# A change to a kernel

A Trainium2 kernel in Tile for eight cores. Each change is traced through the code before it is run; then its result is given, and at the end why.

## The reference

~~~python
import numpy as np
import jax
import jax.numpy as jnp
def _softmax(x, axis=-1):
    return jax.nn.softmax(x, axis=axis)
def _gelu(x):
    return jax.nn.gelu(x, approximate=True)
def _silu(x):
    return jax.nn.silu(x)
def _sigmoid(x):
    return jax.nn.sigmoid(x)
def _layernorm(x, axis=-1, eps=1e-05):
    m = jnp.mean(x, axis=axis, keepdims=True)
    v = jnp.var(x, axis=axis, keepdims=True)
    return (x - m) / jnp.sqrt(v + eps)
def _scatter_add(tgt, idx, src, axis=0):
    return tgt.at[idx].add(src)
def _segment_sum(src, seg, n):
    return jax.ops.segment_sum(src, seg, n)
kernel_name = 'mk_vit_tower_d1_tok_img2048_r4_a6f3b7'
def setup_float32(seed: int=0):
    np.random.seed(seed)
    _w = jnp.asarray
    def _rec_inputs():
        import jax
        import jax.numpy as jnp
        _rk = jax.random.key(0)
        x = -0.00286756 + 0.998052 * jax.random.normal(jax.random.fold_in(_rk, 1), (16, 192, 64, 2), jnp.float32)
        return x
    x = _rec_inputs()
    def _L0_tok_setup():
        import jax, jax.numpy as jnp
        import numpy as np
        H = 192
        N = 64
        CH = 1
        NSSM = 192
        L_VAL = 512
        key = jax.random.key(0)
        k_dt, k_C = jax.random.split(key, 2)
        log_dt = np.log(0.001) + jax.random.uniform(k_dt, (H,), dtype=jnp.float32) * (np.log(0.1) - np.log(0.001))
        B_ri = jnp.concatenate([jnp.ones((NSSM, N, 1), jnp.float32), jnp.zeros((NSSM, N, 1), jnp.float32)], axis=-1)
        inv_A_real = jnp.full((NSSM, N), np.log(0.5), dtype=jnp.float32)
        A_imag = jnp.tile(np.pi * jnp.arange(N, dtype=jnp.float32)[None, :], (NSSM, 1))
        C_ri = jax.random.normal(k_C, (CH, H, N, 2), dtype=jnp.float32)
        return {'log_dt': log_dt, 'B_ri': B_ri, 'inv_A_real': inv_A_real, 'A_imag': A_imag, 'C_ri': C_ri, 'L': L_VAL}
    _L0_tok_all = _L0_tok_setup()
    _L0_tok_in = {k: v for k, v in _L0_tok_all.items() if k in ('log_dt', 'B_ri', 'inv_A_real', 'A_imag')}
    del _L0_tok_all
    def _L0_attn_setup():
        import jax, jax.numpy as jnp
        import numpy as np
        B, S, HID = (1, 1024, 512)
        NH, NKV, D = (16, 4, 128)
        QPG = NH // NKV
        GROUP = (QPG + 2) * D
        TOTAL = NKV * GROUP
        key = jax.random.key(0)
        k0, k1, k2 = jax.random.split(key, 3)
        x = jax.random.normal(k0, (B, S, HID), dtype=jnp.float32)
        weight_qkv = jax.random.normal(k1, (TOTAL, HID), dtype=jnp.float32) * 0.02
        weight_proj = jax.random.normal(k2, (HID, NH * D), dtype=jnp.float32) * 0.02
        return {'x': x, 'weight_qkv': weight_qkv, 'weight_proj': weight_proj}
    _L0_attn_all = _L0_attn_setup()
    _L0_attn_in = {k: v for k, v in _L0_attn_all.items() if k in ('weight_qkv', 'weight_proj')}
    del _L0_attn_all
    def _L0_ffn_setup():
        import jax, jax.numpy as jnp
        import numpy as np
        TOP_K = 8
        key = jax.random.key(0)
        k1, k2, k3 = jax.random.split(key, 3)
        B, S, H, E = (4, 1024, 512, 64)
        hidden_states = jax.random.normal(k1, (B, S, H), dtype=jnp.float32)
        router_weight = jax.random.normal(k2, (E, H), dtype=jnp.float32)
        router_bias = jnp.zeros((E,), dtype=jnp.float32)
        expert_bias = jax.random.normal(k3, (E, H), dtype=jnp.float32) * 0.1
        return {'hidden_states': hidden_states, 'router_weight': router_weight, 'router_bias': router_bias, 'expert_bias': expert_bias}
    _L0_ffn_all = _L0_ffn_setup()
    _L0_ffn_in = {k: v for k, v in _L0_ffn_all.items() if k in ('router_weight', 'router_bias', 'expert_bias')}
    del _L0_ffn_all
    return {'x': x, 'L0_tok_log_dt': _L0_tok_in['log_dt'], 'L0_tok_B_ri': _L0_tok_in['B_ri'], 'L0_tok_inv_A_real': _L0_tok_in['inv_A_real'], 'L0_tok_A_imag': _L0_tok_in['A_imag'], 'L0_attn_weight_qkv': _L0_attn_in['weight_qkv'], 'L0_attn_weight_proj': _L0_attn_in['weight_proj'], 'L0_ffn_router_weight': _L0_ffn_in['router_weight'], 'L0_ffn_router_bias': _L0_ffn_in['router_bias'], 'L0_ffn_expert_bias': _L0_ffn_in['expert_bias']}
def reference_float32(x, L0_tok_log_dt, L0_tok_B_ri, L0_tok_inv_A_real, L0_tok_A_imag, L0_attn_weight_qkv, L0_attn_weight_proj, L0_ffn_router_weight, L0_ffn_router_bias, L0_ffn_expert_bias):
    import jax
    import jax.numpy as jnp
    def _L0_tok_ref(log_dt, B_ri, inv_A_real, A_imag, C_ri, L):
        import jax, jax.numpy as jnp
        import numpy as np
        H = 192
        N = 64
        CH = 1
        NSSM = 192
        L_VAL = 512
        dt = jnp.exp(log_dt)
        A = -jnp.exp(inv_A_real) + 1j * A_imag
        rep = H // A.shape[0]
        A = jnp.tile(A, (rep, 1))
        B = B_ri[..., 0] + 1j * B_ri[..., 1]
        B = jnp.tile(B, (rep, 1))[None]
        C = C_ri[..., 0] + 1j * C_ri[..., 1]
        C = (B[:, None, :, :] * C).reshape(-1, H, N)
        dtA = A * dt[:, None]
        C = C * (jnp.exp(dtA) - 1.0) / A
        ell = jnp.arange(L, dtype=jnp.float32)
        V = jnp.exp(dtA[:, :, None] * ell)
        K = 2.0 * jnp.einsum('chn,hnl->chl', C, V).real
        return K.astype(jnp.float32)
    def _L0_attn_ref(x, weight_qkv, weight_proj):
        import jax, jax.numpy as jnp
        import numpy as np
        B, S, HID = (1, 1024, 512)
        NH, NKV, D = (16, 4, 128)
        QPG = NH // NKV
        GROUP = (QPG + 2) * D
        TOTAL = NKV * GROUP
        b, s, _ = x.shape
        qkv = jnp.einsum('bsh,ph->bsp', x, weight_qkv).reshape(b, s, NKV, GROUP)
        q = qkv[..., :QPG * D].reshape(b, s, NKV, QPG, D)
        k = qkv[..., QPG * D:(QPG + 1) * D]
        v = qkv[..., (QPG + 1) * D:]
        scale = 1.0 / jnp.sqrt(jnp.float32(D))
        scores = jnp.einsum('bsgqd,btgd->bgqst', q, k) * scale
        causal = jnp.tril(jnp.ones((s, s), dtype=bool))
        scores = jnp.where(causal, scores, jnp.finfo(scores.dtype).min)
        attn = jax.nn.softmax(scores, axis=-1)
        out = jnp.einsum('bgqst,btgd->bsgqd', attn, v)
        out = out.reshape(b, s, NH * D)
        return jnp.einsum('bse,he->bsh', out, weight_proj)
    def _L0_ffn_ref(hidden_states, router_weight, router_bias, expert_bias):
        import jax, jax.numpy as jnp
        import numpy as np
        TOP_K = 8
        B, S, H = hidden_states.shape
        flat = hidden_states.reshape(B * S, H)
        logits = jnp.einsum('th,eh->te', flat, router_weight) + router_bias
        scores = jax.nn.softmax(logits, axis=-1)
        topk_w, topk_idx = jax.lax.top_k(scores, TOP_K)
        gathered_bias = expert_bias[topk_idx]
        out = flat * jnp.sum(topk_w, axis=-1, keepdims=True) + jnp.einsum('tk,tkh->th', topk_w, gathered_bias)
        return out.reshape(B, S, H)
    h = _L0_tok_ref(L0_tok_log_dt, L0_tok_B_ri, L0_tok_inv_A_real, L0_tok_A_imag, x, 512)
    h = h + _L0_attn_ref(_layernorm(h, axis=-1), L0_attn_weight_qkv, L0_attn_weight_proj)
    h = h + _L0_ffn_ref(_layernorm(h, axis=-1), L0_ffn_router_weight, L0_ffn_router_bias, L0_ffn_expert_bias)
    return h
_drawn_inputs = setup_float32
def setup_float32(seed=0):
    import zlib
    import numpy as np
    out = dict(_drawn_inputs(seed))
    spreads = {'L0_tok_inv_A_real': (-0.6931471824645996, 0.2), 'L0_ffn_router_bias': (0.0, 2.0)}
    factors = {}
    for name, (base, spread) in spreads.items():
        noise = np.random.default_rng([zlib.crc32(name.encode()), seed]).standard_normal(out[name].shape)
        drawn = base * np.exp(spread * noise) if base else spread * noise
        out[name] = jnp.asarray(drawn.astype(out[name].dtype))
    for name, factor in factors.items():
        out[name] = (out[name] * factor).astype(out[name].dtype)
    return out
def setup_inputs():
    return {k: jnp.asarray(v).astype(jnp.bfloat16) for k, v in setup_float32(0).items()}
def reference(**inputs):
    out = reference_float32(**{k: v.astype(jnp.float32) for k, v in inputs.items()})
    return jax.tree.map(lambda v: v.astype(jnp.bfloat16), out)
~~~

## The kernel

This version passes the check below.

~~~python
import math
from contextlib import ExitStack
import ml_dtypes
import numpy as np
from concourse import mybir
from concourse.kernels.custom_comms.mesh import tile_mesh_alltoall_device, tile_mesh_allgather_device
F32 = mybir.dt.float32
I32 = mybir.dt.int32
I16 = mybir.dt.int16
BF16 = mybir.dt.bfloat16
ACT = mybir.ActivationFunctionType
ALU = mybir.AluOpType
AX = mybir.AxisListType
NCORE = 8
B, H, N, L = 16, 192, 64, 512
HL = H // NCORE
CB = B // NCORE
TOK = CB * H
NA = L // 128
NH, NKV, D = 16, 4, 128
E_ = 64
GROUPS = [list(range(8))]
TWO_PI = 2.0 * math.pi
SIN_SCALE = TWO_PI * (1.0 - 1e-6) / 65536.0
NEG = -1.0e30
EPS = 1e-5
def input_shard_spec():
    ax = ("core_a", "core_b", "hbm")
    return {
        "x": (None, ax, None, None),
        "L0_tok_log_dt": (ax,),
        "L0_tok_B_ri": (ax, None, None),
        "L0_tok_inv_A_real": (ax, None),
        "L0_tok_A_imag": (ax, None),
        "L0_attn_weight_qkv": (ax, None),
        "L0_attn_weight_proj": (None, ax),
    }
NW = HL * 128
NG = 2 * HL * NA
B1, B0 = 8, 16
HM = 16
NM = HM * (B1 + B0)
ND = (HL - HM) * 128
KF, KR = 100, 56
MAGIC = 12582912.0
MAGIC_TURN = MAGIC * 65536.0
def _tables():
    bf = ml_dtypes.bfloat16
    df = np.zeros((KF, NW + NG), np.float32)
    dr = np.zeros((KR, NM + NG + ND), np.float32)
    for h in range(HL):
        for piece in range(3):
            row = 32 * piece + h
            df[row, h * 128 : (h + 1) * 128] = np.arange(128) - 64
            for g in range(2):
                o = g * HL * NA + h * NA
                df[row, NW + o : NW + o + NA] = 128.0 * np.arange(NA) + 64
        for piece in range(2):
            row = 32 * piece + h
            if h < HM:
                dr[row, h * B1 : (h + 1) * B1] = B0 * np.arange(B1)
                o = HM * B1 + h * B0
                dr[row, o : o + B0] = np.arange(B0)
            else:
                o = NM + NG + (h - HM) * 128
                dr[row, o : o + 128] = np.arange(128)
            for g in range(2):
                o = g * HL * NA + h * NA
                dr[row, NM + o : NM + o + NA] = 128.0 * np.arange(NA)
    df[96, :NW] = 1.0
    df[97, NW : NW + HL * NA] = 1.0
    df[98, NW + HL * NA :] = 1.0
    df[99, :NW] = 1.0
    off = np.zeros((128, 128), np.float32)
    q = 16384.0
    off[96, :64] = q
    off[97, :64], off[97, 64:] = q, 2 * q
    off[98, :64], off[98, 64:] = 2 * q, -q
    off[99] = MAGIC
    ident = np.eye(128, dtype=np.float32)
    i = np.arange(128)
    mask0 = np.where(i[None, :] <= i[:, None], 0.0, NEG)
    mask1 = np.where(np.arange(64)[None, :] <= (i % 64)[:, None], 0.0, NEG)
    consts = np.concatenate([ident, off, mask0, mask1], axis=1)
    return df.astype(bf), dr.astype(bf), consts.astype(bf)
def kernel(tc, ins, outs):
    nc = tc.nc
    out = outs[0]
    df_np, dr_np, consts_np = _tables()
    df_d = nc.inline_tensor(df_np)
    dr_d = nc.inline_tensor(dr_np)
    consts_d = nc.inline_tensor(consts_np)
    x, log_dt, B_ri = ins["x"], ins["L0_tok_log_dt"], ins["L0_tok_B_ri"]
    invA, A_im = ins["L0_tok_inv_A_real"], ins["L0_tok_A_imag"]
    wqkv, wproj = ins["L0_attn_weight_qkv"], ins["L0_attn_weight_proj"]
    wr, rb, eb = ins["L0_ffn_router_weight"], ins["L0_ffn_router_bias"], ins["L0_ffn_expert_bias"]
    V, G, A, T = nc.vector, nc.gpsimd, nc.scalar, nc.tensor
    with ExitStack() as st:
        const = st.enter_context(tc.tile_pool(name="const", bufs=1))
        big = st.enter_context(tc.tile_pool(name="big", bufs=1))
        psum = st.enter_context(tc.psum_pool(name="psum", bufs=1))
        ssm_cm = tc.tile_pool(name="ssm", bufs=1)
        ssm = ssm_cm.__enter__()
        def ps(shape, dt, tag, name):
            return psum.tile(shape, dt, tag=tag, bufs=2, name=name)
        par = ssm.tile([HL, 4, 2, N], BF16, name="par")
        ldt_b = ssm.tile([HL, 1], BF16, name="ldt_b")
        bri = ssm.tile([HL, N, 2], BF16, name="bri")
        cst = const.tile([128, 448], BF16, name="cst")
        df = ssm.tile([KF, NW + NG], BF16, name="df")
        dr = ssm.tile([KR, NM + NG + ND], BF16, name="dr")
        xin = ssm.tile([128, 3, N, 2], BF16, name="xin")
        wq_nat = ssm.tile([128, 3, 512], BF16, name="wq_nat")
        wp_nat = const.tile([128, 4, 256], BF16, name="wp_nat")
        wr_nat = const.tile([E_, 512], BF16, name="wr_nat")
        rb_t = const.tile([1, E_], BF16, name="rb_t")
        eb_t = const.tile([E_, 512], BF16, name="eb_t")
        nc.sync.dma_start(out=par[:, 0], in_=A_im[:, :].unsqueeze(1).broadcast_to([HL, 2, N]))
        A.dma_start(out=ldt_b[:], in_=log_dt[:].unsqueeze(1))
        nc.sync.dma_start(out=par[:, 1], in_=invA[:, :].unsqueeze(1).broadcast_to([HL, 2, N]))
        A.dma_start(out=cst[:], in_=consts_d[:, :])
        nc.sync.dma_start(out=dr[:], in_=dr_d[:, :])
        A.dma_start(out=bri[:], in_=B_ri[:, :, :])
        nc.sync.dma_start(out=wq_nat[:], in_=wqkv[:, :].rearrange("(j p) f -> p j f", p=128))
        nc.sync.dma_start(out=df[:], in_=df_d[:, :])
        nc.sync.dma_start(
            out=xin[:].rearrange("p j n r -> p j (n r)"),
            in_=x[:, :, :, :].rearrange("c h n r -> (c h) (n r)").rearrange("(j p) f -> p j f", p=128),
        )
        nc.sync.dma_start(out=wp_nat[:], in_=wproj[:, :].rearrange("(m p) e -> p m e", p=128))
        nc.sync.dma_start(out=wr_nat[:], in_=wr[:, :])
        nc.sync.dma_start(out=rb_t[:], in_=rb[:].unsqueeze(0))
        nc.sync.dma_start(out=eb_t[:], in_=eb[:, :])
        ident = cst[:, 0:128]
        mask0 = cst[:, 256:384]
        mask1 = cst[:, 384:448]
        epst = const.tile([128, 1], F32, name="epst")
        G.memset(epst[:], EPS)
        lr = ssm.tile([KR, 128], BF16, name="lr")
        G.memset(lr[:], 0.0)
        onesd = const.tile([128, 128], BF16, name="onesd")
        G.memset(onesd[:], 1.0 / L)
        ones = const.tile([1, 128], BF16, name="ones")
        G.memset(ones[:], 1.0)
        pb = []
        for i in range(2):
            t = const.tile([128, 4, CB, 64], BF16, name=f"pb{i}")
            G.memset(t[:], 0.0)
            pb.append(t)
        order = tc.manual_schedule(
            engines={mybir.EngineType.PE, mybir.EngineType.DVE, mybir.EngineType.Activation}
        )
        order.__enter__()
        warm = ssm.tile([1, 1], F32, name="warm")
        A.activation(warm[:], epst[0:1], ACT.Exp)
        P2 = [HL, 2 * N]
        dt = ssm.tile([HL, 1], F32, name="dt")
        A.activation(dt[:], ldt_b[:], ACT.Exp)
        eA = ssm.tile(P2, F32, name="eA")
        A.activation(eA[:], par[:, 1].rearrange("h d n -> h (d n)"), ACT.Exp)
        ldx = ssm.tile(P2, BF16, name="ldx")
        V.tensor_copy(ldx[:], ldt_b[:].broadcast_to(P2))
        lf = ssm.tile([128, 128], BF16, name="lf")
        V.tensor_copy(lf[:], cst[:, 128:256])
        f, fr, re = (ssm.tile(P2, F32, name=n) for n in ("f", "fr", "re"))
        V.tensor_scalar(re[:], eA[:], dt[:], -1.0, op0=ALU.mult, op1=ALU.mult)
        V.tensor_scalar(f[:], par[:, 0].rearrange("h d n -> h (d n)"), dt[:], 65536.0 / TWO_PI, op0=ALU.mult, op1=ALU.mult)
        rrem = ssm.tile(P2, F32, name="rrem")
        G.tensor_copy(lr[0:HL], re[:])
        G.tensor_tensor(rrem[:], re[:], lr[0:HL], op=ALU.subtract)
        G.tensor_copy(lr[32 : 32 + HL], rrem[:])
        V.tensor_scalar(fr[:], f[:], MAGIC_TURN, MAGIC_TURN, op0=ALU.add, op1=ALU.subtract)
        V.tensor_tensor(fr[:], f[:], fr[:], op=ALU.subtract)
        rem = fr
        for piece in range(3):
            view = lf[32 * piece : 32 * piece + HL, :]
            V.tensor_copy(view, rem[:])
            if piece < 2:
                nxt = ssm.tile(P2, F32, name=f"rem{piece}")
                V.tensor_tensor(nxt[:], rem[:], view, op=ALU.subtract)
                rem = nxt
        for r in range(2):
            G.tensor_copy(par[:, 2 + r], bri[:, :, r].unsqueeze(1).broadcast_to([HL, 2, N]))
        prT = ps([128, 5, HL], BF16, "o", "prT")
        T.transpose(prT[:, 4], ldx[:], ident[:HL, :HL])
        for j in (1, 0, 2, 3):
            T.transpose(prT[:, j], par[:, j].rearrange("h d n -> h (d n)"), ident[:HL, :HL])
        def small(name, k=1, dtp=F32):
            return ssm.tile([128, k, HL] if k > 1 else [128, HL], dtp, name=name)
        dtT, eAT, pT = small("dtT"), small("eAT"), small("pT", 3)
        A.activation(dtT[:], prT[:, 4], ACT.Exp)
        A.activation(eAT[:], prT[:, 1], ACT.Exp)
        V.tensor_copy(pT[:, 0], prT[:, 0])
        V.tensor_copy(pT[:, 1:3], prT[:, 2:4])
        aimT, bT = pT[:, 0], pT[:, 1:3]
        yi = small("yi", 2, I32)
        reT = small("reT")
        V.tensor_tensor(reT[:], eAT[:], dtT[:], op=ALU.mult)
        V.scalar_tensor_tensor(yi[:, 0], aimT, 65536.0 / TWO_PI, dtT[:], op0=ALU.mult, op1=ALU.mult)
        V.scalar_tensor_tensor(yi[:, 1], aimT, 32768.0 / TWO_PI, dtT[:], op0=ALU.mult, op1=ALU.mult)
        th = small("th")
        A.activation(th[:], reT[:], ACT.Tanh, scale=-0.5)
        den, a2 = small("den"), small("a2")
        G.tensor_tensor(den[:], eAT[:], eAT[:], op=ALU.mult)
        G.tensor_tensor(a2[:], aimT, aimT, op=ALU.mult)
        G.tensor_tensor(den[:], den[:], a2[:], op=ALU.add)
        mm = ssm.tile([128, NM], F32, name="mm")
        gmag = ssm.tile([128, NG], F32, name="gmag")
        mag = ssm.tile([128, HL, B1, B0], BF16, name="mag")
        magf = mag[:].rearrange("p h b c -> p (h b c)")
        for o, n, dst in (
            (0, NM, mm[:]),
            (NM, NG, gmag[:]),
            (NM + NG, 512, magf[:, HM * 128 : HM * 128 + 512]),
            (NM + NG + 512, 512, magf[:, HM * 128 + 512 :]),
        ):
            pr = ps([128, 512], F32, "q", "pr")
            T.matmul(pr[:, :n], lr[:], dr[:, o : o + n], start=True, stop=True)
            A.activation(dst, pr[:, :n], ACT.Exp)
        m1 = mm[:, 0 : HM * B1].rearrange("p (h b) -> p h b", h=HM)
        m0 = mm[:, HM * B1 :].rearrange("p (h b) -> p h b", h=HM)
        for i in range(4):
            hs = slice(4 * i, 4 * i + 4)
            G.tensor_tensor(
                mag[:, hs],
                m1[:, hs].unsqueeze(3).broadcast_to([128, 4, B1, B0]),
                m0[:, hs].unsqueeze(2).broadcast_to([128, 4, B1, B0]),
                op=ALU.mult,
            )
        def low16(ap):
            return ap.bitcast(I16)[..., ::2]
        sn = ssm.tile([128, NW], BF16, name="sn")
        wst = ssm.tile([128, NW], BF16, name="wst")
        def phase(o, n):
            pf = ps([128, 512], F32, "s", "pf")
            T.matmul(pf[:, :n], lf[0:KF, :], df[:, o : o + n], start=True, stop=True)
            return pf
        def sine(i):
            pf = phase(i * 512, 512)
            A.activation(sn[:, i * 512 : (i + 1) * 512], low16(pf[:]), ACT.Sin, scale=SIN_SCALE)
        def weight(i):
            s = slice(i * 512, (i + 1) * 512)
            V.tensor_tensor(wst[:, s], magf[:, s], sn[:, s], op=ALU.mult)
        pfg = phase(NW, NG)
        ti = ssm.tile([128, NG], I32, name="ti")
        V.tensor_copy(ti[:], pfg[:, :NG])
        A.preload_act_table(ACT.Sin)
        syh = small("syh", 2)
        A.activation(
            syh[:].rearrange("p k h -> p (k h)"),
            low16(yi[:].rearrange("p k h -> p (k h)")),
            ACT.Sin,
            scale=SIN_SCALE,
        )
        gsin = ssm.tile([128, NG], F32, name="gsin")
        A.activation(gsin[:], low16(ti[:]), ACT.Sin, scale=SIN_SCALE)
        sine(0)
        wq_mine = ssm.tile([128, NA, 384], BF16, name="wq_mine")
        for half in range(2):
            tp = ps([128, 2, 512], BF16, "t", "tp")
            for k in range(2):
                for j in range(3):
                    a = half * 2 + k
                    T.transpose(tp[:, k, j * 128 : (j + 1) * 128], wq_nat[:, j, a * 128 : (a + 1) * 128], ident)
            V.tensor_copy(wq_mine[:, half * 2 : half * 2 + 2], tp[:, :, 0:384])
        wqT = big.tile([128, NCORE, NA, 384], BF16, name="wqT")
        tile_mesh_allgather_device(
            tc,
            wqT[:].rearrange("p r a e -> p r (a e)"),
            wq_mine[:].rearrange("p a e -> p (a e)"),
            "R p f -> S p R f",
            replica_groups=GROUPS,
        )
        sine(1)
        cT = []
        for r in range(2):
            ct = ps([128, 3, 128], BF16, "o", "ct")
            for j in range(3):
                dup = ssm.tile([128, 2, N], BF16, tag="dup", bufs=3, name="dup")
                G.tensor_copy(dup[:], xin[:, j, :, r].unsqueeze(1).broadcast_to([128, 2, N]))
                T.transpose(ct[:, j, :], dup[:].rearrange("p d n -> p (d n)"), ident)
            cs = ssm.tile([128, B, HL], BF16, name=f"cs{r}")
            A.copy(cs[:].rearrange("p c h -> p (c h)"), ct[:].rearrange("p j q -> p (j q)"))
            cT.append(cs)
        for i in range(2, 6):
            sine(i)
        A.preload_act_table_set("natural_log_exp_and_others")
        p, s2, t0 = small("p"), small("s2"), small("t0")
        sy, sh = syh[:, 0], syh[:, 1]
        V.tensor_scalar(p[:], th[:], 1.0, None, op0=ALU.add)
        V.scalar_tensor_tensor(den[:], th[:], 1.0, den[:], op0=ALU.subtract, op1=ALU.mult)
        V.reciprocal(den[:], den[:])
        def b2(ap):
            return ap.unsqueeze(1).broadcast_to([128, 2, HL])
        e1 = small("e1", 2)
        ma, mb, pp, bb, qq = small("ma", 2), small("mb", 2), small("pp", 2), small("bb", 2), small("qq", 2)
        V.scalar_tensor_tensor(bb[:], bT, 2.0, b2(den[:]), op0=ALU.mult, op1=ALU.mult)
        V.scalar_tensor_tensor(s2[:], sh, 2.0, sh, op0=ALU.mult, op1=ALU.mult)
        V.tensor_tensor(e1[:, 1], p[:], sy, op=ALU.mult)
        V.tensor_tensor(t0[:], s2[:], p[:], op=ALU.mult)
        gs = ssm.tile([128, 2, HL, NA], F32, name="gs")
        V.tensor_tensor(gs[:].rearrange("p g h a -> p (g h a)"), gmag[:], gsin[:], op=ALU.mult)
        V.scalar_tensor_tensor(e1[:, 0], th[:], 2.0, t0[:], op0=ALU.mult, op1=ALU.subtract)
        V.tensor_tensor(ma[:], e1[:], b2(eAT[:]), op=ALU.mult)
        V.tensor_tensor(mb[:], e1[:], b2(aimT), op=ALU.mult)
        V.tensor_tensor(pp[:, 0], ma[:, 0], mb[:, 1], op=ALU.subtract)
        V.tensor_tensor(pp[:, 1], mb[:, 0], ma[:, 1], op=ALU.add)
        V.tensor_tensor(ma[:], pp[:], b2(bb[:, 0]), op=ALU.mult)
        V.tensor_tensor(mb[:], pp[:], b2(bb[:, 1]), op=ALU.mult)
        V.tensor_tensor(qq[:, 0], ma[:, 0], mb[:, 1], op=ALU.subtract)
        V.tensor_tensor(qq[:, 1], mb[:, 0], ma[:, 1], op=ALU.add)
        xr = ssm.tile([128, 2, HL, NA], F32, name="xr")
        xi = ssm.tile([128, 2, HL, NA], F32, name="xi")
        g12 = ssm.tile([128, 2, HL, NA], F32, name="g12")
        for dst, k in ((xr, 0), (xi, 1)):
            V.tensor_tensor(
                dst[:],
                gs[:],
                qq[:, k].unsqueeze(1).unsqueeze(3).broadcast_to([128, 2, HL, NA]),
                op=ALU.mult,
            )
        V.tensor_tensor(g12[:, 0], xr[:, 0], xi[:, 1], op=ALU.add)
        V.tensor_tensor(g12[:, 1], xr[:, 1], xi[:, 0], op=ALU.subtract)
        u = ssm.tile([128, 2, HL, NA, B], BF16, name="u")
        def outer(eng, hg, r):
            hs = slice(hg * 8, hg * 8 + 8)
            cv = cT[r][:, :, hs].rearrange("p c h -> p h c").unsqueeze(2).broadcast_to([128, 8, NA, B])
            gv = g12[:, r, hs].unsqueeze(3).broadcast_to([128, 8, NA, B])
            eng.tensor_tensor(u[:, r, hs], cv, gv, op=ALU.mult)
        snd_h = big.tile([128, B, NA, HL], BF16, name="snd_h")
        snd_x = big.tile([128, B, NA, HL], BF16, name="snd_x")
        sq = ssm.tile([128, 3, B, NA, 8], BF16, name="sq")
        def ssm_heads(hg):
            kp = ps([128, 8, NA, B], F32, "o", "kp")
            for h8 in range(8):
                h = hg * 8 + h8
                for r in range(2):
                    T.matmul(
                        kp[:, h8].rearrange("p a c -> p (a c)"),
                        wst[:, h * 128 : (h + 1) * 128],
                        u[:, r, h].rearrange("p a c -> p (a c)"),
                        start=r == 0,
                        stop=r == 1,
                    )
            hv = snd_h[:, :, :, hg * 8 : hg * 8 + 8]
            A.copy(hv.rearrange("p c a h -> p a c h"), kp[:].rearrange("p h a c -> p a c h"))
            V.tensor_tensor(sq[:, hg], hv, hv, op=ALU.mult)
            return hv
        def norm_stats(hg, hv):
            stt = ps([128, 2, B, 8], F32, "q", "stt")
            for k, src in enumerate((hv, sq[:, hg])):
                for a in range(NA):
                    T.matmul(stt[:, k], onesd[:], src[:, :, a], start=a == 0, stop=a == NA - 1)
            m2, mub, var, rstd = (
                ssm.tile([128, B, 8], d, tag=n, bufs=2, name=n) for n, d in (("m2", F32), ("mub", BF16), ("var", F32), ("rstd", BF16))
            )
            A.activation(m2[:], stt[:, 0], ACT.Square)
            V.tensor_copy(mub[:], stt[:, 0])
            V.tensor_tensor(var[:], stt[:, 1], m2[:], op=ALU.subtract)
            A.activation(var[:], var[:], ACT.Ln, bias=epst[:])
            A.activation(rstd[:], var[:], ACT.Exp, scale=-0.5)
            xv = snd_x[:, :, :, hg * 8 : hg * 8 + 8]
            V.tensor_tensor(xv, hv, mub[:].unsqueeze(2).broadcast_to([128, B, NA, 8]), op=ALU.subtract)
            return xv, rstd
        def normalise(xv, rstd):
            V.tensor_tensor(xv, xv, rstd[:].unsqueeze(2).broadcast_to([128, B, NA, 8]), op=ALU.mult)
        weight(0)
        outer(V, 0, 0)
        outer(G, 0, 1)
        weight(1)
        outer(G, 2, 0)
        outer(V, 1, 0)
        outer(V, 1, 1)
        weight(2)
        weight(3)
        h0 = ssm_heads(0)
        outer(V, 2, 1)
        h1 = ssm_heads(1)
        weight(4)
        weight(5)
        n0 = norm_stats(0, h0)
        h2 = ssm_heads(2)
        normalise(*n0)
        n1 = norm_stats(1, h1)
        normalise(*n1)
        n2 = norm_stats(2, h2)
        normalise(*n2)
        rx = big.tile([128, NCORE, CB, NA, HL], BF16, name="rx")
        rh = big.tile([128, NCORE, CB, NA, HL], BF16, name="rh")
        for src, dst in ((snd_x, rx), (snd_h, rh)):
            tile_mesh_alltoall_device(
                tc,
                dst[:].rearrange("p s c a h -> p s (c a h)"),
                src[:].rearrange("p (s c) a h -> p s (c a h)", c=CB),
                replica_groups=GROUPS,
            )
        wp_mine = big.tile([128, 2, 576], BF16, name="wp_mine")
        tp = ps([128, 2, 512], BF16, "t", "tp2")
        for k in range(2):
            for m in range(4):
                T.transpose(tp[:, k, m * 128 : (m + 1) * 128], wp_nat[:, m, k * 128 : (k + 1) * 128], ident)
        V.tensor_copy(wp_mine[:, :, 0:512], tp[:])
        wsum = const.tile([E_, 1], F32, name="wsum")
        V.tensor_reduce(wsum[:], wr_nat[:], axis=AX.X, op=ALU.add)
        wrc = const.tile([E_, 512], BF16, name="wrc")
        V.tensor_scalar(wsum[:], wsum[:], -1.0 / L, None, op0=ALU.mult)
        V.tensor_scalar(wrc[:], wr_nat[:], wsum[:], None, op0=ALU.add)
        wrT = const.tile([128, NA, E_], BF16, name="wrT")
        tp = ps([128, NA, E_], BF16, "t", "tp3")
        for a in range(NA):
            T.transpose(tp[:, a, :], wrc[:, a * 128 : (a + 1) * 128], ident[:E_, :E_])
        V.tensor_copy(wrT[:], tp[:])
        rp = ps([128, 2, E_], F32, "o", "rp")
        for k in range(2):
            for m in range(4):
                T.matmul(rp[:, k], wp_nat[:, m, k * 128 : (k + 1) * 128], wrT[:, m], start=m == 0, stop=m == 3)
        A.copy(wp_mine[:, :, 512:576], rp[:])
        rbp = ps([128, E_], F32, "o", "rbp")
        T.matmul(rbp[:], ones[:], rb_t[:], start=True, stop=True)
        rbb = const.tile([128, E_], F32, name="rbb")
        A.copy(rbb[:], rbp[:])
        wpT = big.tile([128, NCORE, 2, 576], BF16, name="wpT")
        tile_mesh_allgather_device(
            tc,
            wpT[:].rearrange("p r k e -> p r (k e)"),
            wp_mine[:].rearrange("p k e -> p (k e)"),
            "R p f -> S p R f",
            replica_groups=GROUPS,
        )
        order.__exit__(None, None, None)
        ssm_cm.__exit__(None, None, None)
        sb = st.enter_context(tc.tile_pool(name="sb", bufs=2, reuse_waits="tile"))
        xT = big.tile([128, NA, TOK], BF16, name="xT")
        hT = big.tile([128, NA, TOK], BF16, name="hT")
        for dst, src in ((xT, rx), (hT, rh)):
            for o, n, c, r, h in ((0, 192, 0, 0, 0), (256, 120, 1, 0, 0), (376, 8, 1, 5, 0), (192, 16, 1, 5, 8), (208, 48, 1, 6, 0)):
                if n < HL:
                    G.tensor_copy(dst[:, :, o : o + n], src[:, r, c, :, h : h + n])
                else:
                    G.tensor_copy(
                        dst[:, :, o : o + n].rearrange("p a (r h) -> p a r h", h=HL),
                        src[:, r : r + n // HL, c].rearrange("p r a h -> p a r h"),
                    )
        scale = 1.0 / math.sqrt(D)
        oT = big.tile([128, NH, TOK], BF16, name="oT")
        vs = []
        def project_v():
            for t in range(3):
                vp = ps([128, NKV, D], F32, "q", "vp")
                for a in range(NA):
                    T.matmul(vp[:], xT[:, a, t * 128 : (t + 1) * 128], wqT[:, 1::2, a, 256:384], start=a == 0, stop=a == NA - 1)
                vt = const.tile([128, NKV, D], BF16, name=f"v{t}")
                A.copy(vt[:], vp[:])
                vs.append(vt)
        def project_qk(g):
            q0 = sb.tile([128, 4, CB, 128], BF16, tag="q0", name="q0")
            q1 = sb.tile([128, CB, 4, 64], BF16, tag="q1", name="q1")
            kt = sb.tile([128, TOK], BF16, tag="kt", name="kt")
            def proj(i):
                blk = g * 6 + i
                pp = ps([128, TOK], F32, "q", "qkp")
                for a in range(NA):
                    T.matmul(
                        pp[:].rearrange("p (c r h) -> p c r h", c=CB, r=NCORE),
                        wqT[:, blk // 3, a, (blk % 3) * 128 : (blk % 3 + 1) * 128],
                        rx[:, :, :, a].rearrange("p r c h -> p c r h"),
                        start=a == 0,
                        stop=a == NA - 1,
                    )
                v = pp[:].rearrange("p (c s) -> p c s", c=CB)
                return v[:, :, 0:128], v[:, :, 128:192]
            lo, hi = proj(4)
            A.copy(kt[:].rearrange("p (k s) -> p k s", k=3)[:, 0:3:2], lo)
            A.copy(kt[:, 128:256].rearrange("p (c s) -> p c s", c=CB), hi)
            for i in range(4):
                lo, hi = proj(i)
                V.tensor_scalar(q0[:, i], lo, scale, None, op0=ALU.mult)
                A.mul(q1[:, :, i], hi, scale)
            return q0, q1, kt
        def softmax(g, c, qk, p1):
            q0, q1, kt = qk
            kc = kt[:, c * 192 : c * 192 + 192]
            ko, mo = (0, 128) if c == 0 else (64, 0)
            s0 = ps([128, 4, 128], F32, "s", "s0")
            T.matmul(s0[:], ident, mask0.unsqueeze(1).broadcast_to([128, 4, 128]), start=True, stop=False)
            for i in range(4):
                T.matmul(s0[:, i], q0[:, i, c], kc[:, ko : ko + 128], start=False, stop=i == 3)
            s1_ = ps([128, 2, 192], F32, "s", "s1_")
            T.matmul(
                s1_[:, :, mo : mo + 64], ident, mask1.unsqueeze(1).broadcast_to([128, 2, 64]),
                start=True, stop=False, skip_group_check=True,
            )
            for i in range(2):
                T.matmul(
                    s1_[:, i], q1[:, c, 2 * i : 2 * i + 2].rearrange("p i s -> p (i s)"), kc,
                    start=False, stop=i == 1, skip_group_check=True,
                )
            nm = sb.tile([128, 6], F32, tag="nm", bufs=3, name="nm")
            V.tensor_reduce(nm[:, 0:4], s0[:], axis=AX.X, op=ALU.max, negate=True)
            V.tensor_reduce(nm[:, 4:6], s1_[:], axis=AX.X, op=ALU.max, negate=True)
            ss = sb.tile([128, 6], F32, tag="ss", bufs=3, name="ss")
            p0 = sb.tile([128, 4, 128], BF16, tag="p0", bufs=3, name="p0")
            for i in range(4):
                A.activation(p0[:, i], s0[:, i], ACT.Exp, bias=nm[:, i : i + 1], accum_out=ss[:, i : i + 1])
            for i in range(2):
                A.activation(p1[:, i, c], s1_[:, i], ACT.Exp, bias=nm[:, 4 + i : 5 + i], accum_out=ss[:, 4 + i : 5 + i])
            rs = sb.tile([128, 6], F32, tag="rs6", bufs=3, name="rs6")
            V.reciprocal(rs[:], ss[:])
            for i in range(4):
                if i < 2:
                    V.tensor_scalar(p0[:, i], p0[:, i], rs[:, i : i + 1], None, op0=ALU.mult)
                else:
                    G.tensor_scalar(p0[:, i], p0[:, i], rs[:, i : i + 1], 1.0, op0=ALU.mult, op1=ALU.mult)
            V.tensor_scalar(p1[:, 0, c], p1[:, 0, c], rs[:, 4:5], None, op0=ALU.mult)
            G.tensor_scalar(p1[:, 1, c], p1[:, 1, c], rs[:, 5:6], 1.0, op0=ALU.mult, op1=ALU.mult)
            return p0
        def attend(g, p0s, p1):
            pbg = pb[g % 2]
            p1f = p1[:].rearrange("p i c t -> p i (c t)")
            ptss = []
            for c in range(CB):
                pt = ps([128, 1024], BF16, "t", "pt")
                for i in range(4):
                    T.transpose(pt[:, i * 128 : (i + 1) * 128], p0s[c][:, i], ident)
                ko = 0 if c == 0 else 256
                for i in range(2):
                    T.transpose(pt[:, 512 + i * 128 : 640 + i * 128], p1f[:, i, ko : ko + 128], ident)
                if c == 1:
                    for i in range(2):
                        T.transpose(pt[:, 768 + i * 128 : 896 + i * 128], p1f[:, i, 128:256], ident)
                pts = sb.tile([128, 768], BF16, tag="pts", bufs=3, name="pts")
                V.tensor_copy(pts[:], pt[:, 0:768])
                ptss.append(pts)
                if c == 1:
                    pt2 = pt[:, 768:1024].rearrange("p (i s) -> p i s", i=4)
                    V.tensor_copy(pbg[0:64, :, 0], pt2[0:64])
                    A.copy(pbg[64:128, :, 1], pt2[64:128])
            og = oT[:, 4 * g : 4 * g + 4]
            for c in range(CB):
                op = ps([128, 4, 128], F32, "o", "op")
                T.matmul(op[:].rearrange("p i s -> p (i s)"), vs[2 * c][:, g], ptss[c][:, 0:512], start=True, stop=True)
                (V.tensor_copy if c else A.copy)(og[:, :, 256 * c : 256 * c + 128], op[:])
            op = ps([128, 4, CB, 64], F32, "o", "op1")
            T.matmul(op[:], vs[1][:, g], pbg[:], start=True, stop=False)
            for c in range(CB):
                T.matmul(
                    op[:, :, c], vs[2 * c][:, g], ptss[c][:, 512:768].rearrange("p (i s) -> p i s", i=4),
                    start=False, stop=c == 1,
                )
            V.tensor_copy(og[:, :, 128:256], op[:].rearrange("p i c s -> p i (c s)"))
        qk = project_qk(0)
        for g in range(NKV):
            p1 = sb.tile([128, 2, CB, 192], BF16, tag="p1", name="p1")
            p0s = [softmax(g, c, qk, p1) for c in range(CB)]
            if g == 0:
                project_v()
            if g + 1 < NKV:
                qk = project_qk(g + 1)
            attend(g, p0s, p1)
        every_all = big.tile([128, 3, NCORE, 512], BF16, name="every_all")
        for t in range(3):
            ts = slice(t * 128, (t + 1) * 128)
            acc = ps([128, 512], F32, "q", "acc")
            lg = ps([128, E_], F32, "s", "lg")
            for a in range(NA):
                T.matmul(lg[:], hT[:, a, ts], wrT[:, a], start=a == 0, stop=False)
                T.matmul(acc[:, a * 128 : (a + 1) * 128], hT[:, a, ts], ident, start=a == 0, stop=False)
            for k in range(NH):
                T.matmul(acc[:], oT[:, k, ts], wpT[:, k // 2, k % 2, 0:512], start=False, stop=k == NH - 1)
                T.matmul(lg[:], oT[:, k, ts], wpT[:, k // 2, k % 2, 512:576], start=False, stop=k == NH - 1)
            w = lambda shape, name, dtp=F32: sb.tile(shape, dtp, tag=name, name=name)
            st6, mv, rs = w([128, 6], "st6"), w([128, 2], "mv"), w([128, 1], "rs")
            V.bn_stats(st6[:], acc[:])
            V.bn_aggr(mv[:], st6[:])
            A.activation(rs[:], mv[:, 1:2], ACT.Ln, bias=epst[:])
            A.activation(rs[:], rs[:], ACT.Exp, scale=-0.5)
            lo, t8 = w([128, E_], "lo"), w([128, 8], "t8")
            V.scalar_tensor_tensor(lo[:], lg[:], rs[:], rbb[:], op0=ALU.mult, op1=ALU.add)
            V.max(t8[:], lo[:])
            nmx, e, z, e8, sk = w([128, 1], "nmx"), w([128, E_], "e"), w([128, 1], "z"), w([128, 8], "e8"), w([128, 1], "sk")
            V.tensor_scalar(nmx[:], t8[:, 0:1], -1.0, None, op0=ALU.mult)
            A.activation(e[:], lo[:], ACT.Exp, bias=nmx[:], accum_out=z[:])
            A.activation(e8[:], t8[:], ACT.Exp, bias=nmx[:], accum_out=sk[:])
            mr = w([128, E_], "mr")
            V.match_replace(mr[:], t8[:], lo[:], -3.0e38)
            wt = w([128, E_], "wt", BF16)
            V.scalar_tensor_tensor(wt[:], mr[:], -2.9e38, e[:], op0=ALU.is_lt, op1=ALU.mult)
            wp_ = ps([E_, 128], BF16, "t", "wp_")
            T.transpose(wp_[:], wt[:], ident)
            wT = w([E_, 128], "wT", BF16)
            V.tensor_copy(wT[:], wp_[:])
            pe = ps([128, 512], F32, "o", "pe")
            T.matmul(pe[:], wT[:], eb_t[:], start=True, stop=True)
            rz, rsS, al, be = w([128, 1], "rz"), w([128, 1], "rsS"), w([128, 1], "al"), w([128, 1], "be")
            V.reciprocal(rz[:], z[:])
            V.scalar_tensor_tensor(rsS[:], sk[:], rz[:], rs[:], op0=ALU.mult, op1=ALU.mult)
            V.tensor_scalar(al[:], rsS[:], 1.0, None, op0=ALU.add)
            V.scalar_tensor_tensor(be[:], rsS[:], -1.0, mv[:, 0:1], op0=ALU.mult, op1=ALU.mult)
            base = w([128, 512], "base")
            A.activation(base[:], acc[:], ACT.Identity, bias=be[:], scale=al[:])
            mine = sb.tile([128, 512], BF16, tag="mine", bufs=3, name="mine")
            V.scalar_tensor_tensor(mine[:], pe[:], rz[:], base[:], op0=ALU.mult, op1=ALU.add)
            every = every_all[:, t]
            tile_mesh_allgather_device(tc, every, mine[:], "R p f -> S p R f", replica_groups=GROUPS)
            ov = out[:, :, :].rearrange("(r c) h l -> c h r l", c=CB)
            if t == 0:
                nc.sync.dma_start(out=ov[0, 0:128], in_=every)
            elif t == 2:
                nc.sync.dma_start(out=ov[1, 0:128], in_=every)
            else:
                nc.sync.dma_start(out=ov[0, 128:192], in_=every[0:64])
                A.dma_start(out=ov[1, 128:192], in_=every[64:128])
~~~

## The check

Each version is built for the chip and then run in the instruction-level simulator with its race detector on. The run must end, and the outputs must be finite and agree with the reference within bounds. A version can fail by a data race, a semaphore race, a deadlock, NaN or inf, wrong values, a read of memory that it has not written, or a refusal by the build. The simulator fills memory that was never written with NaN and refuses most reads of bytes that still belong to an earlier tile. Tile gives a tile its slot at its first write; tiles of one tag take their slots in the order in which the code first writes them, while other ready work may be reordered; a deadlock over slots is found when the kernel is built. The race detector takes semaphore waits and drains, with what follows from them, as order. Queue order serves between TensorE's matmuls and transposes, except in the row-tile case below; on another engine it does not order a compute instruction's write after an earlier compute instruction's read, whatever the distance. It also counts as data races, when nothing orders them, two engines on one PSUM bank and 32-partition quadrant, reads included; two matmuls from different row tiles of one tiling mode into one bank and quadrant; and two Pool instructions in which different Q7 cores both read or both write the same 16 partitions, the cores being counted from each operand's start partition. A wait on an engine's compute instruction covers its earlier compute instructions. Most reads of SBUF or PSUM bytes last written under another tensor's name are refused, padding included.

## Change 1, to the kernel above

~~~diff
--- before.py
+++ after.py
@@ -51,10 +51,10 @@
     for h in range(HL):
         for piece in range(3):
             row = 32 * piece + h
-            df[row, h * 128 : (h + 1) * 128] = np.arange(128) - 64
+            df[row, NG + h * 128 : NG + (h + 1) * 128] = np.arange(128) - 64
             for g in range(2):
                 o = g * HL * NA + h * NA
-                df[row, NW + o : NW + o + NA] = 128.0 * np.arange(NA) + 64
+                df[row, o : o + NA] = 128.0 * np.arange(NA) + 64
         for piece in range(2):
             row = 32 * piece + h
             if h < HM:
@@ -67,21 +67,23 @@
             for g in range(2):
                 o = g * HL * NA + h * NA
                 dr[row, NM + o : NM + o + NA] = 128.0 * np.arange(NA)
-    df[96, :NW] = 1.0
-    df[97, NW : NW + HL * NA] = 1.0
-    df[98, NW + HL * NA :] = 1.0
-    df[99, :NW] = 1.0
+    df[96, NG:] = 1.0
+    df[97, :NG] = 1.0
+    df[98, HL * NA : NG] = 1.0
+    df[99, NG:] = 1.0
     off = np.zeros((128, 128), np.float32)
     q = 16384.0
-    off[96, :64] = q
-    off[97, :64], off[97, 64:] = q, 2 * q
-    off[98, :64], off[98, 64:] = 2 * q, -q
+    off[96, 0::2] = q
+    off[97, 0::2], off[97, 1::2] = q, -q
+    off[98, :] = 2 * q
     off[99] = MAGIC
+    swap = np.zeros((128, 128), np.float32)
+    swap[np.arange(128), np.arange(128) ^ 1] = 1.0
     ident = np.eye(128, dtype=np.float32)
     i = np.arange(128)
     mask0 = np.where(i[None, :] <= i[:, None], 0.0, NEG)
     mask1 = np.where(np.arange(64)[None, :] <= (i % 64)[:, None], 0.0, NEG)
-    consts = np.concatenate([ident, off, mask0, mask1], axis=1)
+    consts = np.concatenate([ident, off, swap, mask0, mask1], axis=1)
     return df.astype(bf), dr.astype(bf), consts.astype(bf)
 def kernel(tc, ins, outs):
     nc = tc.nc
@@ -103,37 +105,41 @@
         ssm = ssm_cm.__enter__()
         def ps(shape, dt, tag, name):
             return psum.tile(shape, dt, tag=tag, bufs=2, name=name)
-        par = ssm.tile([HL, 4, 2, N], BF16, name="par")
+        aim_b = ssm.tile([HL, N], BF16, name="aim_b")
+        inv_b = ssm.tile([HL, N], BF16, name="inv_b")
         ldt_b = ssm.tile([HL, 1], BF16, name="ldt_b")
         bri = ssm.tile([HL, N, 2], BF16, name="bri")
-        cst = const.tile([128, 448], BF16, name="cst")
+        cst = const.tile([128, 576], BF16, name="cst")
         df = ssm.tile([KF, NW + NG], BF16, name="df")
         dr = ssm.tile([KR, NM + NG + ND], BF16, name="dr")
-        xin = ssm.tile([128, 3, N, 2], BF16, name="xin")
+        xin = ssm.tile([128, 3, N * 2], BF16, name="xin")
         wq_nat = ssm.tile([128, 3, 512], BF16, name="wq_nat")
         wp_nat = const.tile([128, 4, 256], BF16, name="wp_nat")
         wr_nat = const.tile([E_, 512], BF16, name="wr_nat")
         rb_t = const.tile([1, E_], BF16, name="rb_t")
         eb_t = const.tile([E_, 512], BF16, name="eb_t")
-        nc.sync.dma_start(out=par[:, 0], in_=A_im[:, :].unsqueeze(1).broadcast_to([HL, 2, N]))
+        nc.sync.dma_start(out=inv_b[:], in_=invA[:, :])
         A.dma_start(out=ldt_b[:], in_=log_dt[:].unsqueeze(1))
-        nc.sync.dma_start(out=par[:, 1], in_=invA[:, :].unsqueeze(1).broadcast_to([HL, 2, N]))
-        A.dma_start(out=cst[:], in_=consts_d[:, :])
+        nc.sync.dma_start(out=aim_b[:], in_=A_im[:, :])
+        A.dma_start(out=cst[:, 0:256], in_=consts_d[:, 0:256])
         nc.sync.dma_start(out=dr[:], in_=dr_d[:, :])
         A.dma_start(out=bri[:], in_=B_ri[:, :, :])
+        nc.sync.dma_start(out=df[:, 0:1216], in_=df_d[:, 0:1216])
         nc.sync.dma_start(out=wq_nat[:], in_=wqkv[:, :].rearrange("(j p) f -> p j f", p=128))
-        nc.sync.dma_start(out=df[:], in_=df_d[:, :])
         nc.sync.dma_start(
-            out=xin[:].rearrange("p j n r -> p j (n r)"),
+            out=xin[:],
             in_=x[:, :, :, :].rearrange("c h n r -> (c h) (n r)").rearrange("(j p) f -> p j f", p=128),
         )
+        nc.sync.dma_start(out=df[:, 1216:], in_=df_d[:, 1216:])
+        nc.sync.dma_start(out=cst[:, 256:], in_=consts_d[:, 256:])
         nc.sync.dma_start(out=wp_nat[:], in_=wproj[:, :].rearrange("(m p) e -> p m e", p=128))
         nc.sync.dma_start(out=wr_nat[:], in_=wr[:, :])
         nc.sync.dma_start(out=rb_t[:], in_=rb[:].unsqueeze(0))
         nc.sync.dma_start(out=eb_t[:], in_=eb[:, :])
         ident = cst[:, 0:128]
-        mask0 = cst[:, 256:384]
-        mask1 = cst[:, 384:448]
+        swap = cst[:, 256:384]
+        mask0 = cst[:, 384:512]
+        mask1 = cst[:, 512:576]
         epst = const.tile([128, 1], F32, name="epst")
         G.memset(epst[:], EPS)
         lr = ssm.tile([KR, 128], BF16, name="lr")
@@ -142,56 +148,57 @@
         G.memset(onesd[:], 1.0 / L)
         ones = const.tile([1, 128], BF16, name="ones")
         G.memset(ones[:], 1.0)
-        pb = []
-        for i in range(2):
-            t = const.tile([128, 4, CB, 64], BF16, name=f"pb{i}")
-            G.memset(t[:], 0.0)
-            pb.append(t)
         order = tc.manual_schedule(
-            engines={mybir.EngineType.PE, mybir.EngineType.DVE, mybir.EngineType.Activation}
+            engines={mybir.EngineType.PE, mybir.EngineType.DVE, mybir.EngineType.Activation, mybir.EngineType.Pool}
         )
         order.__enter__()
         warm = ssm.tile([1, 1], F32, name="warm")
         A.activation(warm[:], epst[0:1], ACT.Exp)
-        P2 = [HL, 2 * N]
+        P2 = [HL, N, 2]
+        def flat(t):
+            return t.rearrange("h n r -> h (n r)")
+        def two(ap):
+            return ap.unsqueeze(2).broadcast_to(P2)
         dt = ssm.tile([HL, 1], F32, name="dt")
         A.activation(dt[:], ldt_b[:], ACT.Exp)
         eA = ssm.tile(P2, F32, name="eA")
-        A.activation(eA[:], par[:, 1].rearrange("h d n -> h (d n)"), ACT.Exp)
-        ldx = ssm.tile(P2, BF16, name="ldx")
-        V.tensor_copy(ldx[:], ldt_b[:].broadcast_to(P2))
+        A.activation(eA[:], two(inv_b[:]), ACT.Exp)
+        par = ssm.tile([HL, 5, N, 2], BF16, name="par")
+        V.tensor_copy(par[:, 0], ldt_b[:].unsqueeze(2).broadcast_to(P2))
+        V.tensor_copy(par[:, 1], two(inv_b[:]))
+        V.tensor_copy(par[:, 2, :, 0], aim_b[:])
+        V.tensor_scalar(par[:, 2, :, 1], aim_b[:], -1.0, None, op0=ALU.mult)
         lf = ssm.tile([128, 128], BF16, name="lf")
         V.tensor_copy(lf[:], cst[:, 128:256])
         f, fr, re = (ssm.tile(P2, F32, name=n) for n in ("f", "fr", "re"))
         V.tensor_scalar(re[:], eA[:], dt[:], -1.0, op0=ALU.mult, op1=ALU.mult)
-        V.tensor_scalar(f[:], par[:, 0].rearrange("h d n -> h (d n)"), dt[:], 65536.0 / TWO_PI, op0=ALU.mult, op1=ALU.mult)
+        V.tensor_scalar(f[:], two(aim_b[:]), dt[:], 65536.0 / TWO_PI, op0=ALU.mult, op1=ALU.mult)
         rrem = ssm.tile(P2, F32, name="rrem")
-        G.tensor_copy(lr[0:HL], re[:])
-        G.tensor_tensor(rrem[:], re[:], lr[0:HL], op=ALU.subtract)
-        G.tensor_copy(lr[32 : 32 + HL], rrem[:])
+        G.tensor_copy(lr[0:HL], flat(re[:]))
+        G.tensor_tensor(flat(rrem[:]), flat(re[:]), lr[0:HL], op=ALU.subtract)
+        G.tensor_copy(lr[32 : 32 + HL], flat(rrem[:]))
+        G.tensor_copy(par[:, 3], two(bri[:, :, 0]))
+        G.tensor_copy(par[:, 4, :, 0], bri[:, :, 1])
+        G.tensor_scalar(par[:, 4, :, 1], bri[:, :, 1], -1.0, 1.0, op0=ALU.mult, op1=ALU.mult)
         V.tensor_scalar(fr[:], f[:], MAGIC_TURN, MAGIC_TURN, op0=ALU.add, op1=ALU.subtract)
         V.tensor_tensor(fr[:], f[:], fr[:], op=ALU.subtract)
         rem = fr
         for piece in range(3):
             view = lf[32 * piece : 32 * piece + HL, :]
-            V.tensor_copy(view, rem[:])
+            V.tensor_copy(view, flat(rem[:]))
             if piece < 2:
                 nxt = ssm.tile(P2, F32, name=f"rem{piece}")
-                V.tensor_tensor(nxt[:], rem[:], view, op=ALU.subtract)
+                V.tensor_tensor(flat(nxt[:]), flat(rem[:]), view, op=ALU.subtract)
                 rem = nxt
-        for r in range(2):
-            G.tensor_copy(par[:, 2 + r], bri[:, :, r].unsqueeze(1).broadcast_to([HL, 2, N]))
         prT = ps([128, 5, HL], BF16, "o", "prT")
-        T.transpose(prT[:, 4], ldx[:], ident[:HL, :HL])
-        for j in (1, 0, 2, 3):
-            T.transpose(prT[:, j], par[:, j].rearrange("h d n -> h (d n)"), ident[:HL, :HL])
+        for j in range(5):
+            T.transpose(prT[:, j], flat(par[:, j]), ident[:HL, :HL])
         def small(name, k=1, dtp=F32):
             return ssm.tile([128, k, HL] if k > 1 else [128, HL], dtp, name=name)
         dtT, eAT, pT = small("dtT"), small("eAT"), small("pT", 3)
-        A.activation(dtT[:], prT[:, 4], ACT.Exp)
+        A.activation(dtT[:], prT[:, 0], ACT.Exp)
         A.activation(eAT[:], prT[:, 1], ACT.Exp)
-        V.tensor_copy(pT[:, 0], prT[:, 0])
-        V.tensor_copy(pT[:, 1:3], prT[:, 2:4])
+        V.tensor_copy(pT[:], prT[:, 2:5])
         aimT, bT = pT[:, 0], pT[:, 1:3]
         yi = small("yi", 2, I32)
         reT = small("reT")
@@ -236,12 +243,12 @@
             T.matmul(pf[:, :n], lf[0:KF, :], df[:, o : o + n], start=True, stop=True)
             return pf
         def sine(i):
-            pf = phase(i * 512, 512)
+            pf = phase(NG + i * 512, 512)
             A.activation(sn[:, i * 512 : (i + 1) * 512], low16(pf[:]), ACT.Sin, scale=SIN_SCALE)
-        def weight(i):
+        def weight(eng, i):
             s = slice(i * 512, (i + 1) * 512)
-            V.tensor_tensor(wst[:, s], magf[:, s], sn[:, s], op=ALU.mult)
-        pfg = phase(NW, NG)
+            eng.tensor_tensor(wst[:, s], magf[:, s], sn[:, s], op=ALU.mult)
+        pfg = phase(0, NG)
         ti = ssm.tile([128, NG], I32, name="ti")
         V.tensor_copy(ti[:], pfg[:, :NG])
         A.preload_act_table(ACT.Sin)
@@ -272,18 +279,19 @@
             replica_groups=GROUPS,
         )
         sine(1)
-        cT = []
-        for r in range(2):
-            ct = ps([128, 3, 128], BF16, "o", "ct")
-            for j in range(3):
-                dup = ssm.tile([128, 2, N], BF16, tag="dup", bufs=3, name="dup")
-                G.tensor_copy(dup[:], xin[:, j, :, r].unsqueeze(1).broadcast_to([128, 2, N]))
-                T.transpose(ct[:, j, :], dup[:].rearrange("p d n -> p (d n)"), ident)
-            cs = ssm.tile([128, B, HL], BF16, name=f"cs{r}")
-            A.copy(cs[:].rearrange("p c h -> p (c h)"), ct[:].rearrange("p j q -> p (j q)"))
-            cT.append(cs)
+        cT = [ssm.tile([128, B, HL], BF16, name=f"cs{r}") for r in range(2)]
+        ct = ps([128, 3, 128], BF16, "o", "ct")
+        for j in range(3):
+            T.transpose(ct[:, j, :], xin[:, j], ident)
+        A.copy(cT[0][:].rearrange("p c h -> p (c h)"), ct[:].rearrange("p j q -> p (j q)"))
+        weight(G, 0)
+        weight(G, 1)
+        ct1 = ps([128, B, HL], F32, "o", "ct1")
+        T.matmul(ct1[:], swap, cT[0][:], start=True, stop=True)
         for i in range(2, 6):
             sine(i)
+            if i == 3:
+                A.copy(cT[1][:], ct1[:])
         A.preload_act_table_set("natural_log_exp_and_others")
         p, s2, t0 = small("p"), small("s2"), small("t0")
         sy, sh = syh[:, 0], syh[:, 1]
@@ -344,7 +352,10 @@
                     )
             hv = snd_h[:, :, :, hg * 8 : hg * 8 + 8]
             A.copy(hv.rearrange("p c a h -> p a c h"), kp[:].rearrange("p h a c -> p a c h"))
-            V.tensor_tensor(sq[:, hg], hv, hv, op=ALU.mult)
+            if hg < 2:
+                A.activation(sq[:, hg].rearrange("p c a h -> p a c h"), kp[:].rearrange("p h a c -> p a c h"), ACT.Square)
+            else:
+                V.tensor_tensor(sq[:, hg], hv, hv, op=ALU.mult)
             return hv
         def norm_stats(hg, hv):
             stt = ps([128, 2, B, 8], F32, "q", "stt")
@@ -364,27 +375,30 @@
             return xv, rstd
         def normalise(xv, rstd):
             V.tensor_tensor(xv, xv, rstd[:].unsqueeze(2).broadcast_to([128, B, NA, 8]), op=ALU.mult)
-        weight(0)
         outer(V, 0, 0)
         outer(G, 0, 1)
-        weight(1)
         outer(G, 2, 0)
+        weight(V, 2)
         outer(V, 1, 0)
         outer(V, 1, 1)
-        weight(2)
-        weight(3)
+        weight(V, 3)
         h0 = ssm_heads(0)
         outer(V, 2, 1)
+        weight(V, 4)
+        weight(V, 5)
         h1 = ssm_heads(1)
-        weight(4)
-        weight(5)
         n0 = norm_stats(0, h0)
+        normalise(*n0)
         h2 = ssm_heads(2)
-        normalise(*n0)
         n1 = norm_stats(1, h1)
         normalise(*n1)
         n2 = norm_stats(2, h2)
         normalise(*n2)
+        pb = []
+        for i in range(2):
+            t = const.tile([128, 4, CB, 64], BF16, name=f"pb{i}")
+            G.memset(t[:], 0.0)
+            pb.append(t)
         rx = big.tile([128, NCORE, CB, NA, HL], BF16, name="rx")
         rh = big.tile([128, NCORE, CB, NA, HL], BF16, name="rh")
         for src, dst in ((snd_x, rx), (snd_h, rh)):
~~~

### Trace

1. Hunks in order.
 - Tables: `df` columns are reordered, with the `NG` = 192 group columns first and the `NW` = 3072 columns after. Rows 96 to 99 and `off` are rewritten. A `swap` matrix is added, and `cst` grows from 448 to 576 columns.
 - Loads: `par` is replaced by `aim_b` and `inv_b`; `xin` becomes flat; the `df` and `cst` loads are each split in two.
 - `pb` memsets move later, and Pool joins `manual_schedule`.
 - Parameters: partition layout goes from (half, n) to (n, r) interleaved. `par` has 5 planes, with imaginary parts negated on odd rows.
 - `sine` and `phase` offsets shift; `weight` takes an engine.
 - `cT`: `dup` is removed. Three transposes, one for each `j`, give `cT[0]`, and a matmul with `swap` gives `cT[1]` (PSUM tag "o").
 - `ssm_heads`: `sq` for hg 0 and 1 comes from ScalarE `Square` of `kp`.
 - The order of `outer`, `weight` and `normalise` calls changes.

2. Split loads. Does each slice arrive before its reader? `df[:, 0:1216]` covers 192 + 2·512 = 1216 columns, which serves `phase(0, NG)`, `sine(0)` (192:704) and `sine(1)` (704:1216). `sine(2)` starts at 1216 and reads the second piece; `sine(5)` ends at 192 + 3072 = 3264, the width. `cst[:, 0:256]` holds `ident` and `off`; `swap` and the masks fall in 256:576. 128 + 128 + 128 + 128 + 64 = 576 agrees with the concatenation. All are tile writes followed by reads of the same tile, so Tile's dependency tracking supplies the waits.

3. Parameter planes. Plane 0 is log_dt, 1 invA, 2 ±A_imag, 3 B real, 4 ±B imag; all five have both r slots written before `T.transpose(prT[:, j], flat(par[:, j]), ...)`. `prT[:, 0]` feeds `dtT`, `prT[:, 1]` feeds `eAT`, and `prT[:, 2:5]` feeds `pT`. These match. Elementwise shapes [24, 64, 2] and flattened [24, 128] are used consistently. Pool operands are SBUF only.

4. `cT`. `xin[:, j]` is [128, 128] with columns 2n + r, so its transpose puts Re C on even partitions and Im C on odd ones. `swap` exchanges partition p with p ^ 1, so `cT[1]` has Im C on even and Re C on odd. `ct1` is 16·24 = 384 fp32 = 1536 bytes, inside one 2 KiB bank, and a start/stop matmul clears its own bits. Tag "o" with two slots: `prT`, `ct`, `ct1`, then `kp`. `ct` is released by the ScalarE copy and `ct1` by `A.copy(cT[1][:], ct1[:])`, both issued before the first `kp`. No wait cycle appears here.

5. Required algebra. With W = Q·e^{iψ} (times magnitude) and phase φ over m, the head value is Re(C·W)·cos φ − Im(C·W)·sin φ. Rows 96 and 99 on the weight columns give even rows MAGIC + q (cos φ) and odd rows MAGIC (sin φ). Hence:
 - even rows: r = 0 (Re C) needs Wr; r = 1 (Im C) needs −Wi;
 - odd rows: r = 0 (Im C) needs −Wr; r = 1 (Re C) needs −Wi.
 The code forms `g12[:, 0] = xr[:, 0] + xi[:, 1]` and `g12[:, 1] = xr[:, 1] - xi[:, 0]`, that is qr·gs0 + qi·gs1 and qr·gs1 − qi·gs0. Odd rows hold conj(Q), since `par` planes 2 and 4 are negated there, while `f` uses the unsigned `aim_b`.

6. Group offsets needed. Even: gs0 = cos ψ (q), gs1 = −sin ψ (2q) gives qr cos − qi sin = Wr and −qr sin − qi cos = −Wi. Odd, with −qi: gs0 = −cos ψ (−q), gs1 = −sin ψ (2q) gives −qr cos + qi sin = −Wr, and −qr sin − qi cos = −Wi. So g = 0 needs {q, −q} and g = 1 needs 2q on every row. That is the content of `off[97]` and `off[98]`, provided row 97 acts on g = 0 only and row 98 on g = 1 only.

7. Which columns do the selectors cover? Old: `df[97, NW : NW + HL * NA] = 1.0`, 96 columns, g = 0 only. New: `df[97, :NG] = 1.0`, with `NG = 2 * HL * NA` = 192, so columns 0 to 191, both groups. `df[98, HL * NA : NG] = 1.0` covers 96 to 191. Column 0 (h 0, a 0, g 0): even q, odd −q, as needed. Column 48 (h 12, g 0) is likewise right. Column 96 (h 0, g 1): even q + 2q = 3q, odd −q + 2q = q. Column 191 behaves the same.

8. Could anything cancel row 97? The piece rows of `df` end at 64 + 23 = 87, and `lf` is overwritten only on rows 0–23, 32–55 and 64–87, leaving the copied `off` rows 96 to 99. `T.matmul(pf[:, :n], lf[0:KF, :], ...)` has KF = 100, so row 97 takes part. The result is gs1 = sin(ψ + 270°) = −cos ψ on even rows and +cos ψ on odd ones, instead of −sin ψ. No sin ψ term remains. On even rows `g12[:, 0]` becomes (qr − qi)·cos ψ rather than qr cos ψ − qi sin ψ. With A_imag = πn·dt and ψ spanning 64 to 448 steps, this changes every head by an amount comparable to its value. Everything stays finite: the Sin input is still the low 16 bits, so its range is bounded.

9. Remaining places. `kp` is read twice on ScalarE, after the same matmuls; `Square` is already used in `norm_stats` under the same table phase. `sq` has all three hg slices written before `norm_stats` reads them. `weight(G, 0)` and `weight(G, 1)` read `sn` 0:1024, produced by `sine(0)` and `sine(1)` issued earlier, and `magf` 0:1024 from Pool products. Pool in order has `outer(G, 0, 1)` and `outer(G, 2, 0)` after them, needing `g12` and `cT`, neither of which depends on a later Pool instruction. The `pb` memsets come before `attend` uses them. The helper bodies of the collectives are left out.

10. Weighing. The split loads, the swap matmul and the Pool ordering show no failure in the printed lines. The selector row 97 spanning both groups is certain on every schedule: the g = 1 phases are a quarter turn off, so the SSM output and all after it should be finite but wrong. The forecast is a mismatch with the reference.

Verdict before the run: it gives wrong values (chance of passing: 3 in 100).

### Result

The version gave wrong values.

~~~text
AssertionError: relative error 9.935933e-01 > 2e-2
assert 0.9935932697036188 < 0.02
~~~

## Trying a fix

Steps 7 and 8 found this fault. The relative error 9.935933e-01, against the bound 2e-2, is the size of error that `df[97, :NG] = 1.0` would cause. Row 97 must select g = 0 only, as the `NW : NW + HL * NA` range did before the move.

~~~diff
--- before.py
+++ after.py
@@ -69,5 +69,5 @@
                 dr[row, NM + o : NM + o + NA] = 128.0 * np.arange(NA)
     df[96, NG:] = 1.0
-    df[97, :NG] = 1.0
+    df[97, : HL * NA] = 1.0
     df[98, HL * NA : NG] = 1.0
     df[99, NG:] = 1.0
~~~

Row 97 now covers columns 0 to 95 and row 98 covers 96 to 191, so g = 0 gets q or -q and g = 1 gets 2q. The signs then match the conjugated odd rows and the swapped `cT[1]`. Only a table constant changes, so space, waits and order stay as they were. The remaining risk is a second error of value or rounding that the first one hid; none shows in the printed algebra. Chance of passing: 94 in 100.

The patched version passed the check.

The run confirms that limiting `df[97]` to the first group's 96 columns removes the mismatch; it says nothing of how close the values come to the bound, and the patched version was not run on a chip. The patch cures the fault: each group column now gets only its own offset. It changes one table constant, adds no order, and gives up no part of the change. The printed tables show no other place to mend.

## Why change 1 failed

The rule comes from the code: with `off` as this version writes it, each selector row must be 1 on exactly the columns whose offset it carries, because the matmul over `lf[0:KF, :]` adds every row that is active on a column. Before the change `df[97, NW : NW + HL * NA]` ended where `df[98, NW + HL * NA :]` began, which kept the two groups apart. A chip would compute the same wrong phases, since the error is in the data (not run).

The trace in hindsight. Steps 6 to 8 decided it, and their sums for columns 96 to 191 hold on recount.

One slip, in step 8: "With A_imag = πn·dt". The drawn `A_imag` is πn; `dt` is a separate factor applied in forming `f`. The conclusion does not depend on it.

The patched version keeps the split loads, the `swap` matmul, the sign planes and the Pool order, so its pass settles those doubts of steps 2 to 6 and 9 for the simulator. Step 9 says the collectives' helper bodies are left out and draws nothing from them. No second fault showed.

To carry over. When columns of a constant table are reordered and offsets are chosen by selector rows, recompute each selector's column range for every group, and sum all rows active on one column of the second group as well as the first.
